# Bounding the number of indirect scatter DMAs in flight while the front block builds the expert slot list

A Trainium2 kernel in raw Bass, reviewed for correctness before it was run.

## The reference

~~~python
import numpy as np
import jax
import jax.numpy as jnp
def _softmax(x, axis=-1):
    return jax.nn.softmax(x, axis=axis)
def _gelu(x):
    return jax.nn.gelu(x, approximate=True)
def _silu(x):
    return jax.nn.silu(x)
def _sigmoid(x):
    return jax.nn.sigmoid(x)
def _layernorm(x, axis=-1, eps=1e-05):
    m = jnp.mean(x, axis=axis, keepdims=True)
    v = jnp.var(x, axis=axis, keepdims=True)
    return (x - m) / jnp.sqrt(v + eps)
def _scatter_add(tgt, idx, src, axis=0):
    return tgt.at[idx].add(src)
def _segment_sum(src, seg, n):
    return jax.ops.segment_sum(src, seg, n)
kernel_name = 'mk_recurrent_d1_jaxref_r4_06ed44'
def setup_inputs(seed: int=0):
    np.random.seed(seed)
    _w = jnp.asarray
    def _L0_attn_setup():
        import jax, jax.numpy as jnp
        import numpy as np
        import math
        B, Q, D = (2, 512, 256)
        H, R = (16, 12)
        DH = D // H
        RHO = 2.0
        MAX_OFFSET = 6.0
        def _split_heads(y):
            b, q, d = y.shape
            return y.reshape(b, q, H, DH).transpose(0, 2, 1, 3)
        def _sample(seq, pos):
            b, h, q, dh = seq.shape
            low = jnp.clip(jnp.floor(pos), 0, q - 1).astype(jnp.int32)
            high = jnp.clip(jnp.ceil(pos), 0, q - 1).astype(jnp.int32)
            frac = (pos - low.astype(pos.dtype))[..., None]
            bi = jnp.arange(b)[:, None, None, None]
            hi = jnp.arange(h)[None, :, None, None]
            gl = seq[bi, hi, low]
            gh = seq[bi, hi, high]
            return gl * (1.0 - frac) + gh * frac
        key = jax.random.key(seed)
        ks = jax.random.split(key, 16)
        s = 0.02
        inp = {'x': jax.random.normal(ks[0], (B, Q, D), dtype=jnp.float32), 'wq': jax.random.normal(ks[1], (D, D), dtype=jnp.float32) * s, 'bq': jnp.zeros((D,), jnp.float32), 'wk': jax.random.normal(ks[2], (D, D), dtype=jnp.float32) * s, 'bk': jnp.zeros((D,), jnp.float32), 'wv': jax.random.normal(ks[3], (D, D), dtype=jnp.float32) * s, 'bv': jnp.zeros((D,), jnp.float32), 'wo': jax.random.normal(ks[4], (D, D), dtype=jnp.float32) * s, 'bo': jnp.zeros((D,), jnp.float32), 'dw_w': jax.random.normal(ks[5], (D, 1, 3), dtype=jnp.float32) * s, 'dw_b': jnp.zeros((D,), jnp.float32), 'pw_w': jax.random.normal(ks[6], (H * R, D), dtype=jnp.float32) * s, 'pw_b': jnp.zeros((H * R,), jnp.float32), 'rel_scale': jnp.asarray(0.1, jnp.float32)}
        return inp
    _L0_attn_in = _L0_attn_setup()
    def _L0_ffn_setup():
        import jax, jax.numpy as jnp
        import numpy as np
        D, H, N, K = (256, 512, 8, 2)
        B, S = (4, 512)
        key = jax.random.key(seed)
        ks = jax.random.split(key, 4)
        x = jax.random.normal(ks[0], (B, S, D), dtype=jnp.float32)
        Wr = jax.random.normal(ks[1], (N, D), dtype=jnp.float32) / np.sqrt(D)
        br = jnp.zeros((N,), jnp.float32)
        Wl1 = jax.random.normal(ks[2], (N, D, 2 * H), dtype=jnp.float32) / np.sqrt(D)
        bl1 = jnp.zeros((N, 2 * H), jnp.float32)
        Wl2 = jax.random.normal(ks[3], (N, H, D), dtype=jnp.float32) / np.sqrt(H)
        bl2 = jnp.zeros((N, D), jnp.float32)
        biases_N = jnp.zeros((N,), jnp.float32)
        return {'x': x, 'Wr': Wr, 'br': br, 'Wl1': Wl1, 'bl1': bl1, 'Wl2': Wl2, 'bl2': bl2, 'biases_N': biases_N}
    _L0_ffn_in = _L0_ffn_setup()
    _d = {'L0_attn_x': _L0_attn_in['x'], 'L0_attn_wq': _L0_attn_in['wq'], 'L0_attn_bq': _L0_attn_in['bq'], 'L0_attn_wk': _L0_attn_in['wk'], 'L0_attn_bk': _L0_attn_in['bk'], 'L0_attn_wv': _L0_attn_in['wv'], 'L0_attn_bv': _L0_attn_in['bv'], 'L0_attn_wo': _L0_attn_in['wo'], 'L0_attn_bo': _L0_attn_in['bo'], 'L0_attn_dw_w': _L0_attn_in['dw_w'], 'L0_attn_dw_b': _L0_attn_in['dw_b'], 'L0_attn_pw_w': _L0_attn_in['pw_w'], 'L0_attn_pw_b': _L0_attn_in['pw_b'], 'L0_attn_rel_scale': _L0_attn_in['rel_scale'], 'L0_ffn_Wr': _L0_ffn_in['Wr'], 'L0_ffn_br': _L0_ffn_in['br'], 'L0_ffn_Wl1': _L0_ffn_in['Wl1'], 'L0_ffn_bl1': _L0_ffn_in['bl1'], 'L0_ffn_Wl2': _L0_ffn_in['Wl2'], 'L0_ffn_bl2': _L0_ffn_in['bl2'], 'L0_ffn_biases_N': _L0_ffn_in['biases_N']}
    _x0 = _d['L0_attn_x']
    _d['L0_attn_x'] = jax.random.normal(jax.random.fold_in(jax.random.key(seed), 1), (2, 4096, 256), dtype=_x0.dtype)
    del _x0
    return _d
def reference(L0_attn_x, L0_attn_wq, L0_attn_bq, L0_attn_wk, L0_attn_bk, L0_attn_wv, L0_attn_bv, L0_attn_wo, L0_attn_bo, L0_attn_dw_w, L0_attn_dw_b, L0_attn_pw_w, L0_attn_pw_b, L0_attn_rel_scale, L0_ffn_Wr, L0_ffn_br, L0_ffn_Wl1, L0_ffn_bl1, L0_ffn_Wl2, L0_ffn_bl2, L0_ffn_biases_N):
    def _L0_attn_ref(x, wq, bq, wk, bk, wv, bv, wo, bo, dw_w, dw_b, pw_w, pw_b, rel_scale):
        import jax, jax.numpy as jnp
        import numpy as np
        import math
        B, Q, D = (2, 512, 256)
        H, R = (16, 12)
        DH = D // H
        RHO = 2.0
        MAX_OFFSET = 6.0
        def _split_heads(y):
            b, q, d = y.shape
            return y.reshape(b, q, H, DH).transpose(0, 2, 1, 3)
        def _sample(seq, pos):
            b, h, q, dh = seq.shape
            low = jnp.clip(jnp.floor(pos), 0, q - 1).astype(jnp.int32)
            high = jnp.clip(jnp.ceil(pos), 0, q - 1).astype(jnp.int32)
            frac = (pos - low.astype(pos.dtype))[..., None]
            bi = jnp.arange(b)[:, None, None, None]
            hi = jnp.arange(h)[None, :, None, None]
            gl = seq[bi, hi, low]
            gh = seq[bi, hi, high]
            return gl * (1.0 - frac) + gh * frac
        b, q, d = x.shape
        q_lin = x @ wq.T + bq
        qh = _split_heads(q_lin)
        kh = _split_heads(x @ wk.T + bk)
        vh = _split_heads(x @ wv.T + bv)
        feat = q_lin.transpose(0, 2, 1)
        dw = jax.lax.conv_general_dilated(feat, dw_w, window_strides=(1,), padding=[(1, 1)], feature_group_count=D, dimension_numbers=('NCH', 'OIH', 'NCH'))
        dw = dw + dw_b[None, :, None]
        g = jax.nn.gelu(dw, approximate=False)
        off = jnp.einsum('od,bdq->boq', pw_w, g) + pw_b[None, :, None]
        off = off.transpose(0, 2, 1).reshape(b, q, H, R).transpose(0, 2, 1, 3)
        off = jnp.tanh(off) * MAX_OFFSET
        base = jnp.arange(q, dtype=x.dtype)[None, None, :, None]
        anchor = jnp.linspace(-RHO, RHO, R, dtype=x.dtype)[None, None, None, :]
        positions = jnp.clip(base + anchor + off, 0.0, q - 1.0)
        sk = _sample(kh, positions)
        sv = _sample(vh, positions)
        scores = jnp.einsum('bhqd,bhqrd->bhqr', qh, sk) / math.sqrt(DH)
        rel = positions - jnp.arange(q, dtype=x.dtype)[None, None, :, None]
        scores = scores - rel_scale * jnp.abs(rel)
        attn = jax.nn.softmax(scores, axis=-1)
        out = jnp.einsum('bhqr,bhqrd->bhqd', attn, sv)
        out = out.transpose(0, 2, 1, 3).reshape(b, q, d)
        return out @ wo.T + bo
    def _L0_ffn_ref(x, Wr, br, Wl1, bl1, Wl2, bl2, biases_N):
        import jax, jax.numpy as jnp
        import numpy as np
        D, H, N, K = (256, 512, 8, 2)
        B, S = (4, 512)
        Bb, Ss, Dd = x.shape
        scores_BSN = jnp.einsum('bsd,nd->bsn', x, Wr) + br
        w_BSN = jax.nn.softmax(scores_BSN, axis=-1)
        _, idx_BSK = jax.lax.top_k(scores_BSN + biases_N[None, None, :], K)
        val_BSK = jnp.take_along_axis(w_BSN, idx_BSK, axis=-1)
        val_BSK = val_BSK / jnp.sum(val_BSK, axis=-1, keepdims=True)
        M = Bb * Ss
        x_MD = x.reshape(M, Dd)
        idx_MK = idx_BSK.reshape(M, K)
        val_MK = val_BSK.reshape(M, K)
        h_NM2H = jnp.einsum('md,ndh->nmh', x_MD, Wl1) + bl1[:, None, :]
        a_NMH, b_NMH = (h_NM2H[..., :H], h_NM2H[..., H:])
        y_NMD = jnp.einsum('nmh,nhd->nmd', jax.nn.silu(a_NMH) * b_NMH, Wl2) + bl2[:, None, :]
        ew_MN = jnp.zeros((M, N), x.dtype)
        ew_MN = ew_MN.at[jnp.arange(M)[:, None], idx_MK].set(val_MK)
        y_MD = jnp.einsum('mn,nmd->md', ew_MN, y_NMD)
        return y_MD.reshape(Bb, Ss, Dd)
    x = L0_attn_x
    xn = _layernorm(x, axis=-1)
    s = _L0_attn_ref(xn, L0_attn_wq, L0_attn_bq, L0_attn_wk, L0_attn_bk, L0_attn_wv, L0_attn_bv, L0_attn_wo, L0_attn_bo, L0_attn_dw_w, L0_attn_dw_b, L0_attn_pw_w, L0_attn_pw_b, L0_attn_rel_scale)
    g = _silu(_L0_ffn_ref(xn, L0_ffn_Wr, L0_ffn_br, L0_ffn_Wl1, L0_ffn_bl1, L0_ffn_Wl2, L0_ffn_bl2, L0_ffn_biases_N))
    x = x + s * g
    return x
_drawn_inputs = setup_inputs
def setup_inputs(seed=0):
    import zlib
    import numpy as np
    out = dict(_drawn_inputs(seed))
    spreads = {'L0_attn_bq': (0.0, 0.8),
     'L0_attn_bk': (0.0, 0.8),
     'L0_attn_bv': (0.0, 0.8),
     'L0_attn_bo': (0.0, 0.342),
     'L0_attn_dw_b': (0.0, 0.8),
     'L0_attn_pw_b': (0.0, 0.8),
     'L0_ffn_br': (0.0, 0.8),
     'L0_ffn_bl1': (0.0, 0.8),
     'L0_ffn_bl2': (0.0, 0.8),
     'L0_ffn_biases_N': (0.0, 0.8)}
    factors = {'L0_attn_wq': 8.0,
     'L0_attn_wk': 8.0,
     'L0_attn_wv': 4.7,
     'L0_attn_wo': 3.979,
     'L0_attn_dw_w': 8.0,
     'L0_attn_pw_w': 8.0}
    for name, (base, spread) in spreads.items():
        noise = np.random.default_rng([zlib.crc32(name.encode()), seed]).standard_normal(out[name].shape)
        drawn = base * np.exp(spread * noise) if base else spread * noise
        out[name] = jnp.asarray(drawn.astype(out[name].dtype))
    for name, factor in factors.items():
        out[name] = (out[name] * factor).astype(out[name].dtype)
    return out
~~~

## The kernel before

This version passed the check below.

Parts that the change does not touch are left out, as marked.

~~~python
from contextlib import ExitStack
import concourse.bass as bass
import numpy as np
from concourse import mybir
P = 128
F32 = mybir.dt.float32
BF16 = mybir.dt.bfloat16
I32 = mybir.dt.int32
U32 = mybir.dt.uint32
ACT = mybir.ActivationFunctionType
ALU = mybir.AluOpType
AX = mybir.AxisListType
ds = bass.ds
BATCH, SEQ, D = 2, 4096, 256
TOKENS = BATCH * SEQ
TILES = TOKENS // P
KC = D // P
HEADS, SAMPLES = 16, 12
DH = D // HEADS
HR = HEADS * SAMPLES
RHO, MAX_OFFSET = 2.0, 6.0
REACH = int(RHO + MAX_OFFSET)
LN_EPS = 1e-5
EXPERTS, HID, TOPK = 8, 512, 2
NB = 3
HC = HID // P
GROUP = 4
GTOK = GROUP * P
GROUPS_PER_SEQ = SEQ // GTOK
SLOT_PAIRS = TOKENS * TOPK // (2 * P) + EXPERTS - 1
PAIR = 2 * P
SLOTS = SLOT_PAIRS * PAIR
LOW = P
HIGH = SLOTS // LOW
LISTED = TOPK * TILES
COUNT_AT = 1
OPEN_AT = 6
ROWS_AHEAD = 4
BAND_SLOTS = 4
MOE_SLOTS = 8
ROW_SLOTS = 10
MOE_AHEAD = 5
XROW = D + EXPERTS
SPARE = PAIR
GSLOTS = 4
STEPS = TILES // GROUP
TH = GROUP * HEADS
PAIRS = TH * SAMPLES
NJ = 2 * REACH + 1
KNOTS = 2 * REACH
SCALE = float(DH) ** -0.5
BATCHED = 4
HSLOTS = 4
LAG = 2
BLOCKS = 4
RB = SAMPLES // BLOCKS
BQ = BLOCKS * TH
BLOCK_KNOTS = KNOTS - BLOCKS
PARTS = BLOCK_KNOTS + 2
SUB = 32
SUBS = P // SUB
KEYS = SUB + 2 * REACH
BAND = HEADS * KEYS
ROWS = 2 * KEYS
HPAIRS = HEADS // 2
HALF = HPAIRS * DH
RG = P // (2 * DH)
SLOPES = P + 2 * REACH - 1
SKEYS = SUB + 2 * REACH - 1
S_ROW = SKEYS * HPAIRS
S_PITCH = S_ROW + HPAIRS
S_BLOCK = SUB * S_ROW
S_TILE = 2 * SUBS * S_BLOCK
SX_SLOTS = 4
VROWS = TOKENS + P
BAND_SKEW = BAND - 1
PLACES = ("half products", "products", "half scores", "scores", "weights 0", "weights 1", "weights 2", "weights 3", "end")
GATES_AT = ((1, 2, 4, 5, 6), (0, 1, 3, 4, 5, 7), (0, 1, 3, 4, 6, 7), (0, 2, 3, 5, 6, 8), (0, 2, 4, 5, 6), (0, 1, 3, 4, 5, 7),
            (0, 1, 3, 4, 6, 7), (0, 2, 3, 4, 6, 7), (0, 2, 4, 5, 6, 8), (1, 3, 4, 5, 7), (0, 1, 3, 4, 6, 7), (0, 2, 3, 4, 6, 7))
EXPONENT_AFTER = (2, 8, 14, 20, 26, 31, 37, 43, 49, 54, 60, 66)
PREPARE_AFTER = (1, 5, 10, 16, 22, 28, 33, 39, 45, 51, 57, 62, 68)
END_EXPONENT_AT = (0, 14, 28, 42)
END_PREPARE_AT = (6, 21)
END_GATE_AT = (5, 9, 13, 17, 22, 25, 29, 33, 37, 41, 45, 49, 53, 56, 58, 60)
UNITS_AT = ({}, {5: 1, 7: 1}, {1: 1, 3: 1, 5: 1, 7: 1}, {1: 1, 3: 1, 6: 1}, {4: 1, 6: 1})
def anchors():
    step = np.arange(SAMPLES, dtype=np.float32) * np.float32(1.0 / (SAMPLES - 1))
    a = np.float32(-RHO) * (np.float32(1) - step) + np.float32(RHO) * step
    a[-1] = RHO
    return [float(v) for v in a]
class Chain:
    def __init__(self, eng, sem, base=0):
        self.eng, self.sem, self.base, self.n = eng, sem, base, 0
    def count(self, ins):
        self.n += 1
        ins.then_inc(self.sem, 1)
    def wait(self):
        self.eng.wait_ge(self.sem, self.base + self.n)
    def __call__(self, ins):
        self.count(ins)
        self.wait()
def front_block(nc, io, dram, keep):
    with ExitStack() as ctx:
        def sb(name, shape, dt=F32):
            return ctx.enter_context(nc.sbuf_tensor(name, shape, dt))
        def ps(name, shape, dt=F32):
            return ctx.enter_context(nc.psum_tensor(name, shape, dt))
        def sem(name):
            return ctx.enter_context(nc.semaphore(name))
        qT, kT, scores = keep["qT"], keep["kT"], keep["scores"]
        TE = [P, TILES, EXPERTS]
        TE_F = TILES * EXPERTS
        GROUP_F = GROUP * D
        stage = sb("stage", [P, 4 * GROUP_F])
        xn = stage[:, 0:2 * GROUP_F].rearrange("p (u a c) -> p u a c", u=2, a=GROUP)
        v = stage[:, 2 * GROUP_F:].rearrange("p (u a c) -> p u a c", u=2, a=GROUP)
        SX_F = SX_SLOTS * (SUBS // 2) * S_ROW
        Sx = stage[:, 4 * GROUP_F - SX_F:].rearrange("p (u s k) -> p u s k", u=SX_SLOTS, s=SUBS // 2)
        slope_mem = keep["slope"][:]
        pos_mem = keep["pos"][:]
        def per_token(mem, i):
            return mem[:, i * TE_F:(i + 1) * TE_F].rearrange("p (t e) -> p t e", e=EXPERTS)
        prod, biased = per_token(slope_mem, 0), per_token(slope_mem, 1)
        expw, is_top = per_token(pos_mem, 0), per_token(pos_mem, 1)
        chosen = [per_token(stage, k) for k in range(TOPK)]
        assert 2 * TE_F <= GROUP_F and 2 * TE_F <= 2 * PAIRS and TOPK * TE_F + SX_F <= 4 * GROUP_F
        wqk = sb("wqk", [P, KC, 2 * D])
        wvr = sb("wvr", [P, KC, D + EXPERTS])
        br_bc = sb("br_bc", [P, EXPERTS])
        bqk_col = sb("bqk_col", [P, 2 * KC])
        zeros = sb("zeros", [P, D])
        stats = sb("stats", [P, GROUP, 6])
        mv = sb("mv", [P, 2, GROUP, 2])
        var = sb("var", [P, 2, GROUP])
        std = sb("std", [P, 2, GROUP])
        rstd = sb("rstd", [P, GROUP])
        sel_bias = sb("sel_bias", [P, EXPERTS])
        e_first = sb("e_first", [P, EXPERTS])
        top = sb("top", [P, TILES])
        count = prod
        upto = biased
        rank = is_top
        zero_te = sb("zero_te", [P, TILES])
        total = sb("total", [P, EXPERTS])
        below = sb("below", [P, P])
        ones = sb("ones", [P, P])
        rows_i = sb("rows_i", [P, EXPERTS], I32)
        rows = sb("rows", [P, EXPERTS])
        ends = sb("ends", [P, EXPERTS])
        start = sb("start", [P, EXPERTS])
        slot = sb("slot", [P, TOPK, TILES])
        tile_row = sb("tile_row", [1, SLOT_PAIRS])
        tile_exp = sb("tile_exp", [1, SLOT_PAIRS])
        list_f = sb("list_f", [P, HIGH])
        spare_i = sb("spare_i", [P, HIGH], I32)
        token_i = sb("token_i", [P, TOPK * TILES], I32)
        slot_i = sb("slot_i", [P, TOPK, TILES], U32)
        high_part = sb("high_part", [P, TOPK, TILES], U32)
        slot_low = sb("slot_low", [P, TOPK * TILES])
        slot_high = sb("slot_high", [P, TOPK * TILES])
        list_row = high_part[:].rearrange("p k t -> p (k t)")
        dw_w = sb("dw_w", [P, KC, 3])
        dw_b = sb("dw_b", [P, KC])
        pw_w = sb("pw_w", [P, KC, HR])
        pw_b = sb("pw_b", [P, HR])
        anchor = sb("anchor", [P, HEADS, SAMPLES])
        base_i = sb("base_i", [P, SEQ // P], I32)
        base = sb("base", [P, SEQ // P])
        conv = sb("conv", [P, 2, KC, GTOK])
        x_slots = [slope_mem, pos_mem[:, 0:GROUP_F]] + [
            conv[:, u].rearrange("p c q -> p (c q)") for u in range(2)]
        off = sb("off", [P, 2, GROUP, HR])
        pos = sb("pos", [P, 2, GROUP, HR])
        bias_in = pos[0:EXPERTS].rearrange("p u a c -> p (u a c)")[:, 0:2 * D]
        bias_part = sb("bias_part", [EXPERTS, NB, 2 * D], BF16)
        head_i = sb("head_i", [P, 1], I32)
        head_f = sb("head_f", [P, 1])
        head_mask = sb("head_mask", [P, 2])
        qm = sb("qm", [P, 2, KC, 2 * SUBS, 2, SUB])
        pS = ps("pS", [P, RG, 512])
        pQK = ps("pQK", [P, KC, GTOK])
        pOff = ps("pOff", [P, 512])
        pCount = ps("pCount", [P, 2 * EXPERTS])
        weights_in = sem("weights_in")
        bias_loaded = sem("bias_loaded")
        bias_zeroed = sem("bias_zeroed")
        bias_chain = sem("bias_chain")
        bias_stored = sem("bias_stored")
        zeros_set = sem("zeros_set")
        pads_set = sem("pads_set")
        consts = sem("consts")
        x_loaded = [sem(f"x_loaded{u}") for u in range(ROWS_AHEAD)]
        xn_ready = sem("xn_ready")
        xn_stored = [sem(f"xn_stored{u}") for u in range(2)]
        var_ready = sem("var_ready")
        std_ready = sem("std_ready")
        xT_done = sem("xT_done")
        xnT_ready = sem("xnT_ready")
        vr_done = sem("vr_done")
        v_ready = sem("v_ready")
        r_ready = sem("r_ready")
        v_stored = [sem(f"v_stored{u}") for u in range(2)]
        ln_chain = sem("ln_chain")
        qk_done = sem("qk_done")
        qk_ready = sem("qk_ready")
        k_sloped = sem("k_sloped")
        mask_set = sem("mask_set")
        qm_ready = sem("qm_ready")
        s_done = sem("s_done")
        s_ready = sem("s_ready")
        sx_stored = [sem(f"sx_stored{u}") for u in range(SX_SLOTS)]
        conv_chain = sem("conv_chain")
        conv_done = sem("conv_done")
        gel_ready = sem("gel_ready")
        off_done = sem("off_done")
        off_ready = sem("off_ready")
        tanh_ready = sem("tanh_ready")
        base_ready = sem("base_ready")
        pos_chain = sem("pos_chain")
        pos_ready = sem("pos_ready")
        pos_stored = [sem(f"pos_stored{u}") for u in range(2)]
        route_chain = sem("route_chain")
        exp_in = sem("exp_in")
        exp_out = sem("exp_out")
        gates_ready = sem("gates_ready")
        gates_stored = sem("gates_stored")
        totals_ready = sem("totals_ready")
        prefix_ready = sem("prefix_ready")
        list_set = sem("list_set")
        list_rows = sem("list_rows")
        scattered = sem("scattered")
        list_loaded = sem("list_loaded")
        TAIL = VROWS - TOKENS - REACH
        HALVES = SUBS // 2
        WEIGHTS = 16 * 7
        ROUTE_WEIGHTS = WEIGHTS + 16 * 5
        CONSTS = 8
        def qcol(n):
            return n * GTOK + 2 * (n // GROUPS_PER_SEQ) + 1
        def kcol(n):
            return REACH + n * GTOK + n // GROUPS_PER_SEQ
        def base_of(n, a):
            c = n % GROUPS_PER_SEQ * GROUP + a
            return base[:, c:c + 1]
        def x_in(n):
            return x_slots[n % ROWS_AHEAD].rearrange("p (a c) -> p a c", a=GROUP)
        def rows_of(n):
            return slice(n * GTOK, (n + 1) * GTOK)
        block = ctx.enter_context(nc.Block())
        @block.sync
        def _(sp):
            def load_x(n):
                sp.dma_start(x_in(n), io["x"][rows_of(n), :].rearrange("(a p) c -> p a c", p=P)).then_inc(
                    x_loaded[n % ROWS_AHEAD], 16)
            def store_xn(n):
                sp.wait_ge(xn_ready, n + 1)
                sp.dma_start(dram["xn"][rows_of(n), 0:D].rearrange("(a p) c -> p a c", p=P), xn[:, n % 2]).then_inc(
                    xn_stored[n % 2], 16)
            def store_v(n):
                sp.wait_ge(v_ready, 2 * n + 2)
                sp.dma_start(dram["v"][REACH + n * GTOK:REACH + (n + 1) * GTOK, :].rearrange("(a p) c -> p a c", p=P),
                             v[:, n % 2]).then_inc(v_stored[n % 2], 16)
            def store_s(n, a):
                sp.wait_ge(s_ready, n * GROUP + a + 1)
                sp.dma_start(bass.AP(dram["S"].tensor, (n * GROUP + a) * S_TILE, [[S_ROW, P], [4 * S_BLOCK, HALVES], [1, S_ROW]]),
                             Sx[:, a]).then_inc(sx_stored[a], 16)
            def store_pos(n):
                sp.wait_ge(pos_ready, n + 1)
                sp.dma_start(dram["pos"][rows_of(n), :].rearrange("(a p) c -> p a c", p=P), pos[:, n % 2]).then_inc(
                    pos_stored[n % 2], 16)
            def load_opening():
                sp.wait_ge(list_rows, 1)
                for u in range(SX_SLOTS):
                    sp.wait_ge(sx_stored[u], 16)
                sp.wait_ge(pos_stored[0], 16)
                for to, rows in keep["slopes_in"](0):
                    sp.dma_start(to, rows).then_inc(keep["s_loaded"], 16)
                for at, loaded in ((keep["posn"], keep["posn_loaded"]), (keep["posw"], keep["pos_loaded"])):
                    sp.dma_start(at.rearrange("p (a c) -> p a c", a=GROUP),
                                 dram["pos"][rows_of(0), :].rearrange("(a p) c -> p a c", p=P)).then_inc(loaded, 16)
            load_x(0)
            load_x(1)
            load_x(2)
            load_x(3)
            sp.dma_start(bias_in[:, 0:D], io["b_l2"]).then_inc(bias_loaded, 16)
            sp.wait_ge(bias_zeroed, 1)
            sp.dma_start(bias_in[0:1, D:], io["b_o"][None, :]).then_inc(bias_loaded, 16)
            for n in range(STEPS):
                store_xn(n)
                if n + ROWS_AHEAD < STEPS:
                    load_x(n + ROWS_AHEAD)
                if n > 0:
                    store_v(n - 1)
                if n == 1:
                    sp.dma_start(sel_bias[:], io["sel_bias"].partition_broadcast(P)).then_inc(weights_in, 16)
                    sp.dma_start(dw_w[:], io["dw_w"].rearrange("(k p) n -> p k n", p=P)).then_inc(weights_in, 16)
                    sp.dma_start(dw_b[:], io["dw_b"].rearrange("(k p) -> p k", p=P),
                                 allow_slow_non_contiguous=True).then_inc(weights_in, 16)
                    sp.dma_start(pw_w[:], io["pw_wT"].rearrange("(k p) n -> p k n", p=P)).then_inc(weights_in, 16)
                    sp.dma_start(pw_b[:], io["pw_b"].partition_broadcast(P)).then_inc(weights_in, 16)
            store_v(STEPS - 1)
            sp.wait_ge(bias_chain, 2 * NB - 1)
            sp.dma_start(dram["bias"].rearrange("k e n -> e k n"), bias_part[:]).then_inc(bias_stored, 16)
            for n in range(STEPS):
                for a in range(GROUP):
                    store_s(n, a)
                    if a == 1 and n >= 2:
                        store_pos(n - 2)
                if n == OPEN_AT:
                    load_opening()
            store_pos(STEPS - 2)
            store_pos(STEPS - 1)
            sp.wait_ge(pads_set, 16 * 9)
            sp.wait_ge(bias_stored, 16)
            for u in range(2):
                sp.wait_ge(xn_stored[u], 16 * (STEPS // 2))
                sp.wait_ge(v_stored[u], 16 * (STEPS // 2))
                sp.wait_ge(pos_stored[u], 16 * (STEPS // 2))
            for u in range(SX_SLOTS):
                sp.wait_ge(sx_stored[u], 16 * STEPS)
        @block.gpsimd
        def _(pool):
            nc.gpsimd.memset(zeros[:], 0.0).then_inc(zeros_set, 1)
            nc.gpsimd.memset(keep["ident"][:], 0.0).then_inc(zeros_set, 1)
            pool.wait_ge(zeros_set, 2)
            nc.gpsimd.affine_select(out=keep["ident"][:], in_=keep["ident"][:], compare_op=ALU.not_equal, fill=1.0,
                                    base=0, pattern=[[-1, P]], channel_multiplier=1).then_inc(zeros_set, 1)
            for row, rows in ((0, REACH), (REACH + TOKENS, TAIL)):
                pool.dma_start(dram["v"][row:row + rows, :], zeros[0:rows, :]).then_inc(pads_set, 16)
            nc.gpsimd.memset(ones[:], 1.0).then_inc(consts, 1)
            pool.wait_ge(consts, 1)
            nc.gpsimd.affine_select(out=below[:], in_=ones[:], compare_op=ALU.is_gt, fill=0.0, base=0,
                                    pattern=[[1, P]], channel_multiplier=-1).then_inc(consts, 1)
            nc.gpsimd.iota(rows_i[:], pattern=[[-1, EXPERTS]], base=EXPERTS, channel_multiplier=0).then_inc(consts, 1)
            nc.gpsimd.iota(base_i[:], pattern=[[P, SEQ // P]], base=0, channel_multiplier=1).then_inc(consts, 1)
            nc.gpsimd.iota(keep["tile_exp"][:], pattern=[[PAIR, SLOT_PAIRS]], base=0, channel_multiplier=0).then_inc(consts, 1)
            nc.gpsimd.iota(head_i[:], pattern=[[0, 1]], base=0, channel_multiplier=1).then_inc(consts, 1)
            nc.gpsimd.iota(spare_i[:].rearrange("p (n s) -> p n s", s=2), pattern=[[0, HIGH // 2], [P, 2]], base=0,
                           channel_multiplier=1).then_inc(consts, 1)
            nc.gpsimd.iota(token_i[:].rearrange("p (k t) -> p k t", k=TOPK), pattern=[[0, TOPK], [P, TILES]], base=-TOKENS,
                           channel_multiplier=1).then_inc(consts, 1)
            pool.wait_ge(consts, CONSTS)
            pool.dma_start(dram["list"].rearrange("(p n) o -> p (n o)", p=P), spare_i[:]).then_inc(list_set, 16)
            pool.wait_ge(gates_ready, 1)
            for q in range(4):
                some = slice(q * TILES // 4, (q + 1) * TILES // 4)
                pool.dma_start(dram["xn"][0:TOKENS].rearrange("(t p) c -> p t c", p=P)[:, some, D:], scores[:, some]).then_inc(gates_stored, 16)
            pool.wait_ge(list_set, 16)
            pool.wait_ge(list_rows, 1)
            def scatter(some):
                for c in some:
                    nc.gpsimd.indirect_dma_start(
                        out=dram["list"], out_offset=bass.IndirectOffsetOnAxis(ap=list_row[:, c:c + 1], axis=0),
                        in_=token_i[:, c:c + 1], in_offset=None).then_inc(scattered, 16)
            def clear_moe(q):
                pool.wait_ge(pos_ready, 3 * q + 3)
                some = slice(q * TILES // 4, (q + 1) * TILES // 4)
                pool.dma_start(dram["moe"][0:TOKENS].rearrange("(t p) c -> p t c", p=P)[:, some],
                               zeros[:, None, :].broadcast_to([P, TILES // 4, D])).then_inc(pads_set, 16)
            for q in range(4):
                scatter(range(q * LISTED // 4, min((q + 1) * LISTED // 4, LISTED - 8)))
                clear_moe(q)
            scatter(range(LISTED - 8, LISTED))
            pool.dma_start(dram["moe"][TOKENS:, :].rearrange("(s p) c -> p s c", p=P), zeros[:, None, :].broadcast_to([P, 2, D])).then_inc(pads_set, 16)
            pool.dma_start(dram["xn"][TOKENS:, 0:D].rearrange("(s p) c -> p s c", p=P), zeros[:, None, :].broadcast_to([P, 2, D])).then_inc(pads_set, 16)
            pool.dma_start(dram["xn"][TOKENS:, D:].rearrange("(s p) c -> p s c", p=P),
                           zeros[:, None, 0:EXPERTS].broadcast_to([P, 2, EXPERTS])).then_inc(pads_set, 16)
            pool.wait_ge(scattered, 16 * LISTED)
            pool.dma_start(spare_i[:], dram["list"].rearrange("(p n) o -> p (n o)", p=P)).then_inc(list_loaded, 16)
            pool.wait_ge(gates_stored, 16 * 4)
        @block.scalar
        def _(act):
            act.dma_start(wvr[:], io["w_vrT"].rearrange("(k p) n -> p k n", p=P)).then_inc(weights_in, 16)
            act.dma_start(wqk[:, :, 0:D], io["w_qkT"].rearrange("(k p) n -> p k n", p=P)[:, :, 0:D]).then_inc(weights_in, 16)
            act.dma_start(wqk[:, :, D:], io["w_qkT"].rearrange("(k p) n -> p k n", p=P)[:, :, D:]).then_inc(weights_in, 16)
            act.dma_start(keep["rel"][:], io["rel_scale"].partition_broadcast(P)).then_inc(weights_in, 16)
            act.dma_start(keep["b1"][:], io["b_l1T"].rearrange("e p c -> p e c")).then_inc(weights_in, 16)
            act.dma_start(br_bc[:], io["b_r"].partition_broadcast(P)).then_inc(weights_in, 16)
            act.dma_start(bqk_col[:], io["b_qk"].rearrange("(k p) -> p k", p=P),
                          allow_slow_non_contiguous=True).then_inc(weights_in, 16)
            def root(n):
                act.wait_ge(var_ready, n + 1)
                nc.scalar.activation(std[:, n % 2], var[:, n % 2], ACT.Sqrt).then_inc(std_ready, 1)
            def evacuate_x(n):
                act.wait_ge(xT_done, n + 1)
                nc.scalar.activation(qT[:, :, qcol(n):qcol(n) + GTOK], pQK[:], ACT.Identity).then_inc(xnT_ready, 1)
            def evacuate_v(n):
                if n >= 2:
                    act.wait_ge(v_stored[n % 2], 16 * (n // 2))
                for b in range(2):
                    act.wait_ge(vr_done, 2 * n + b + 1)
                    nc.scalar.activation(v[:, n % 2, 2 * b:2 * b + 2], pS[:, 2 * b:2 * b + 2, 0:D],
                                         ACT.Identity).then_inc(v_ready, 1)
                nc.scalar.activation(scores[:, n * GROUP:(n + 1) * GROUP, :], pS[:, :, D:D + EXPERTS],
                                     ACT.Identity).then_inc(r_ready, 1)
            def evacuate_k(m):
                for c in range(KC):
                    act.wait_ge(qk_done, 2 * KC * m + c + 1)
                    nc.scalar.activation(kT[:, c, kcol(m):kcol(m) + GTOK], pQK[:, c], ACT.Identity,
                                         bias=bqk_col[:, KC + c:KC + c + 1]).then_inc(qk_ready, 1)
            def evacuate_q(m):
                act.wait_ge(qk_done, 2 * KC * (m + 1))
                for c in range(KC):
                    nc.scalar.activation(qT[:, c, qcol(m):qcol(m) + GTOK], pQK[:, c], ACT.Identity,
                                         bias=bqk_col[:, c:c + 1]).then_inc(qk_ready, 1)
            def mask_q(n, h):
                act.wait_ge(qk_ready, 2 * KC * (n + 1))
                if n > 0:
                    act.wait_ge(s_done, (n - 1) * GROUP + 2 * h + 2)
                col = qcol(n) + h * 2 * P
                for f in range(2):
                    nc.scalar.activation(qm[:, h, :, :, f], qT[:, :, col:col + 2 * P].rearrange("p c (s r) -> p c s r", r=SUB),
                                         ACT.Identity, scale=head_mask[:, f:f + 1]).then_inc(qm_ready, 1)
            def evacuate_s(n, a):
                N = n * GROUP + a
                act.wait_ge(s_done, N + 1)
                if N == 0:
                    for u in range(2):
                        act.wait_ge(v_stored[u], 16 * (STEPS // 2))
                if n > 0:
                    act.wait_ge(sx_stored[a], 16 * n)
                for s in range(HALVES):
                    ins = nc.scalar.activation(
                        Sx[:, a, s].rearrange("p (k c g) -> p k c g", c=KC, g=RG),
                        pS[:, :, 0:KC * HALVES * SKEYS].rearrange("p g (c s k) -> p s k c g", c=KC, s=HALVES)[:, s],
                        ACT.Identity)
                ins.then_inc(s_ready, 1)
            def gelu(n):
                act.wait_ge(conv_done, n + 1)
                nc.scalar.activation(conv[:, n % 2], conv[:, n % 2], ACT.Gelu).then_inc(gel_ready, 1)
            def bases(n):
                if n >= 2:
                    act.wait_ge(pos_stored[n % 2], 16 * (n // 2))
                for a in range(GROUP):
                    ins = nc.scalar.activation(pos[:, n % 2, a], anchor[:].rearrange("p h r -> p (h r)"), ACT.Identity,
                                               bias=base_of(n, a))
                ins.then_inc(base_ready, 1)
            def tanh(n):
                act.wait_ge(off_ready, 2 * n + 2)
                nc.scalar.activation(off[:, n % 2], off[:, n % 2], ACT.Tanh).then_inc(tanh_ready, 1)
            root(0)
            root(1)
            evacuate_x(0)
            for n in range(STEPS):
                if n + 2 < STEPS:
                    root(n + 2)
                if n + 1 < STEPS:
                    evacuate_x(n + 1)
                evacuate_v(n)
            act.wait_ge(weights_in, ROUTE_WEIGHTS)
            act.wait_ge(mask_set, 1)
            for m in range(2):
                evacuate_k(m)
                evacuate_q(m)
                if m == 0:
                    mask_q(0, 0)
            for n in range(STEPS):
                more = n + 2 < STEPS
                evacuate_s(n, 0)
                mask_q(n, 1)
                if more:
                    evacuate_k(n + 2)
                evacuate_s(n, 1)
                if n + 1 < STEPS:
                    mask_q(n + 1, 0)
                if more:
                    evacuate_q(n + 2)
                if n == STEPS - 1:
                    gelu(n)
                evacuate_s(n, 2)
                if n < STEPS - 1:
                    gelu(n)
                else:
                    bases(n - 1)
                    tanh(n - 1)
                evacuate_s(n, 3)
                if n == 0:
                    act.wait_ge(exp_in, 1)
                    nc.scalar.activation(expw, prod, ACT.Exp).then_inc(exp_out, 1)
                elif n < STEPS - 1:
                    bases(n - 1)
                    tanh(n - 1)
            bases(STEPS - 1)
            tanh(STEPS - 1)
        @block.tensor
        def _(pe):
            def transposes(n):
                pe.wait_ge(xn_ready, n + 1)
                if n > 0:
                    pe.wait_ge(xnT_ready, n)
                for a in range(GROUP):
                    for c in range(KC):
                        tr = nc.tensor.transpose(pQK[:, c, a * P:(a + 1) * P], xn[:, n % 2, a, c * P:(c + 1) * P],
                                                 keep["ident"][:])
                tr.then_inc(xT_done, 1)
            def values(n):
                pe.wait_ge(xnT_ready, n + 1)
                if n > 0:
                    pe.wait_ge(r_ready, n)
                for b in range(2):
                    if n > 0:
                        pe.wait_ge(v_ready, 2 * (n - 1) + b + 1)
                    for a in range(2 * b, 2 * b + 2):
                        for c in range(KC):
                            mm = nc.tensor.matmul(pS[:, a, 0:D + EXPERTS], qT[:, c, qcol(n) + a * P:qcol(n) + (a + 1) * P],
                                                  wvr[:, c], start=(c == 0), stop=(c == KC - 1))
                    mm.then_inc(vr_done, 1)
            def project(m, o):
                for c in range(KC):
                    if m == 0 and o == 0:
                        pe.wait_ge(xnT_ready, STEPS)
                    else:
                        pe.wait_ge(qk_ready, 2 * KC * m + KC * o + c + 1 - KC)
                    first = (1 - o) * D + c * P
                    for k in range(KC):
                        mm = nc.tensor.matmul(pQK[:, c], wqk[:, k, first:first + P], qT[:, k, qcol(m):qcol(m) + GTOK],
                                              start=(k == 0), stop=(k == KC - 1))
                    mm.then_inc(qk_done, 1)
            def head_scores(n, a):
                N = n * GROUP + a
                pe.wait_ge(qm_ready, (2 * n + a // 2 + 1) * 2)
                pe.wait_ge(k_sloped, min(n + 2, STEPS))
                if N == 0:
                    pe.wait_ge(v_ready, 2 * STEPS)
                    pe.wait_ge(r_ready, STEPS)
                else:
                    pe.wait_ge(s_ready, N)
                for c in range(KC):
                    for s in range(SUBS):
                        col = (c * HALVES + s // 2) * SKEYS
                        key = kcol(n) - REACH + a * P + s * SUB
                        for g in range(RG):
                            rows = slice(2 * DH * g, 2 * DH * (g + 1))
                            mm = nc.tensor.matmul(pS[s % 2 * 2 * SUB:(s % 2 + 1) * 2 * SUB, g, col:col + SKEYS],
                                                  qm[rows, a // 2, c, a % 2 * SUBS + s].rearrange("p f r -> p (f r)"),
                                                  kT[rows, c, key:key + SKEYS], start=True, stop=True)
                mm.then_inc(s_done, 1)
            def offsets(n, h):
                pe.wait_ge(gel_ready, n + 1)
                if 2 * n + h > 0:
                    pe.wait_ge(off_ready, 2 * n + h)
                for a in range(2):
                    tok = (2 * h + a) * P
                    for c in range(KC):
                        mm = nc.tensor.matmul(pOff[:, a * HR:(a + 1) * HR], conv[:, n % 2, c, tok:tok + P], pw_w[:, c],
                                              start=(c == 0), stop=(c == KC - 1))
                mm.then_inc(off_done, 1)
            def count_tokens():
                pe.wait_ge(totals_ready, 1)
                pe.wait_ge(consts, 2)
                nc.tensor.matmul(pCount[:, 0:EXPERTS], below[:], total[:], start=True, stop=True)
                nc.tensor.matmul(pCount[:, EXPERTS:2 * EXPERTS], ones[:], total[:], start=True, stop=True).then_inc(
# ... lines 553 to 589 left out
        def _(dve):
            V = nc.vector
# ... lines 592 to 651 left out
            EDGES = (0, GROUPS_PER_SEQ - 1)
# ... lines 653 to 793 left out
def mix_block(nc, io, dram, keep):
    with ExitStack() as ctx:
        def sb(name, shape, dt=F32):
            return ctx.enter_context(nc.sbuf_tensor(name, shape, dt))
        def ps(name, shape, dt=F32):
            return ctx.enter_context(nc.psum_tensor(name, shape, dt))
        def sem(name):
            return ctx.enter_context(nc.semaphore(name))
        W2_F, W1_F, HID_F = HC * EXPERTS * D, 2 * KC * 2 * HID, HSLOTS * HC * PAIR
        ACT_F, XS_F, YS_F = 2 * HC * PAIR, 2 * 2 * XROW, 2 * 2 * D
        MOE_F, UNIT_F = TILES * D, GROUP * D
        LATE_F = 2 * SUBS * D
# ... lines 806 to 840 left out
        G = gslope[:, :, 1:KNOTS + 1]
# ... lines 842 to 912 left out
        LAST = STEPS - 1
        BATCHES = KNOTS // BATCHED
        CHAIN = 5 + 7 + 2 * BATCHES + 2
        BY_SP = STEPS - 4
# ... lines 917 to 1336 left out
        def _(dve):
            V = nc.vector
# ... lines 1339 to 1486 left out
def build(nc, io):
    dram = {
        "xn": nc.dram_tensor("xn_rows", [TOKENS + SPARE, XROW], F32).ap(),
        "S": nc.dram_tensor("S_rows", [TILES, S_TILE], F32).ap(),
        "v": nc.dram_tensor("v_rows", [VROWS, D], F32).ap(),
        "pos": nc.dram_tensor("pos_rows", [TOKENS, HR], F32).ap(),
        "moe": nc.dram_tensor("moe_rows", [TOKENS + SPARE, D], F32).ap(),
        "list": nc.dram_tensor("slot_list", [SLOTS, 1], I32).ap(),
        "bias": nc.dram_tensor("bias_parts", [NB, EXPERTS, 2 * D], BF16).ap(),
        "band": nc.dram_tensor("band_rows", [TOKENS, BAND], F32).ap(),
    }
    with ExitStack() as ctx:
        def sb(name, shape, dt=F32):
            return ctx.enter_context(nc.sbuf_tensor(name, shape, dt))
# ... lines 1501 to 1512 left out
        for name in ("s_loaded", "posn_loaded", "pos_loaded"):
            keep[name] = ctx.enter_context(nc.semaphore(name))
# ... lines 1515 to 1519 left out
        with nc.sbuf_tensor("scores", [P, TILES, EXPERTS], F32) as scores, \
                nc.sbuf_tensor("qT", [P, KC, BATCH * (SEQ + 2)], F32) as qT, \
                nc.sbuf_tensor("kT", [P, KC, TOKENS + 1 + 2 * REACH], F32) as kT:
# ... lines 1523 to 1525 left out
def kernel(**inputs):
# ... lines 1527 to 1554 left out
    io = {k: nc.dram_tensor(f"in_{k}", v.shape, F32, kind="ExternalInput").ap() for k, v in arrays.items()}
    io["out"] = nc.dram_tensor("out", (TOKENS, D), F32, kind="ExternalOutput").ap()
# ... lines 1557 to 1560 left out
~~~

## The change

The front block scatters token numbers into the DRAM slot list with 128 indirect DMAs issued from the GpSimd queue. The change limits how many are outstanding: before scatter `c` is issued, the queue waits on `scattered` until only a small window, `SCATTERS_OPEN = 2`, remains open. The final wait for all scatters and the read-back of the list stay as they were.

~~~diff
--- before.py
+++ after.py
@@ -34,8 +34,9 @@
 HIGH = SLOTS // LOW
 LISTED = TOPK * TILES
 COUNT_AT = 1
 OPEN_AT = 6
+SCATTERS_OPEN = 2
 ROWS_AHEAD = 4
 BAND_SLOTS = 4
 MOE_SLOTS = 8
 ROW_SLOTS = 10
@@ -348,8 +349,10 @@
             pool.wait_ge(list_set, 16)
             pool.wait_ge(list_rows, 1)
             def scatter(some):
                 for c in some:
+                    if c >= SCATTERS_OPEN:
+                        pool.wait_ge(scattered, 16 * (c - SCATTERS_OPEN + 1))
                     nc.gpsimd.indirect_dma_start(
                         out=dram["list"], out_offset=bass.IndirectOffsetOnAxis(ap=list_row[:, c:c + 1], axis=0),
                         in_=token_i[:, c:c + 1], in_offset=None).then_inc(scattered, 16)
             def clear_moe(q):
~~~

## The check

The check is the build for the chip, then a run in the instruction-level simulator with its race detector on. The run must end, and the outputs must be finite and agree with the reference within bounds. The ways it can end:

A. it passes
B. a data race: two accesses to the same memory (SBUF, PSUM or DRAM) that nothing orders, a PSUM bank conflict among them
C. a semaphore race: a wait that different increments can meet, or an increment or clear that is not ordered with a wait and can change what the wait sees
D. deadlock or hang: instructions wait on each other for ever, whether the build finds the cycle, the simulator stops, or the run times out
E. NaN or inf turns up in an output or on the way
F. wrong values: finite, but they differ from the reference by more than the check allows
G. a read of memory that was never written or still holds another tile's data, or an access out of bounds
H. the build refuses the kernel: no space, an operand or instruction that the hardware rules do not allow, or a check of the builder such as low-precision accumulation
I. the chip stops the program with an error

## The review, before the run

**What changed.** `LISTED = TOPK * TILES = 2 * 64 = 128`. For `c >= 2`, Pool now runs `pool.wait_ge(scattered, 16 * (c - SCATTERS_OPEN + 1))`, that is `16 * (c - 1)`, before it issues scatter `c`. Each scatter still does `.then_inc(scattered, 16)`.

**Hang.** Before scatter `c`, the scatters `0..c-1` have been issued and will bring `scattered` to `16 * c`. The wait asks for `16 * (c - 1)`, so it is always reachable.
- The ranges are 0–31, 32–63, 64–95, 96–119 and 120–127. They are contiguous, so `c` equals the number already issued.
- `clear_moe(q)` waits for `pos_ready` at 3, 6, 9 and 12. No shown step of the position path waits for a scatter.
- The last wait, `16 * LISTED = 2048`, is unchanged and matches 128 increments of 16. No cycle found.

**Data in the list.**
- The prefill of `dram["list"]` is ordered by `pool.wait_ge(list_set, 16)`, and the indices by `pool.wait_ge(list_rows, 1)`.
- The read-back into `spare_i` follows the full wait for 2048. `spare_i` as the prefill source is released by `list_set`.
- `token_i` is written before `pool.wait_ge(consts, CONSTS)`. CONSTS is 8: one memset, one affine_select and six iotas.
- The scatters were mutually unordered before and passed. The new waits add no access and remove no order, so no new data race, wrong value or stale read is expected.

**The semaphore itself.** This is the doubtful place. All 128 scatters share one semaphore, and the old code read it only at its full total, where the identity of the increments cannot matter. The new code reads it at intermediate totals while more than one DMA is open.
- At `c = 2` the wait is for 16. Scatters 0 and 1 are both in flight and nothing orders their completion. Scatter 0 alone, scatter 1 alone, or part of each can meet the wait.
- At `c = 3` the wait is for 32. The total can come from any two of scatters 0, 1 and 2, or from partial counts of all three. The same holds at every later `c`.

The Trainium skill's page "DMA: Bandwidth & Descriptors" says that a DMA's sixteen increments come from engines that finish independently. It says two DMAs in flight on one semaphore can meet a wait meant for the first, and it asks for one semaphore per in-flight slot. Issue from a single queue does not give completion order.

The wait therefore does not establish that scatter `c - 2` has finished, which a window of two needs. No later data access depends on that identity, so the values should survive. A detector that checks semaphore use has an ambiguous wait to report regardless of the values.

**How the rest of the kernel treats this.** The shown code never takes an intermediate reading with several unordered DMAs on one semaphore.
- `x_loaded` has four semaphores, `sx_stored` four, and `xn_stored`, `v_stored` and `pos_stored` two each, indexed by slot.
- `gates_stored`, `pads_set` and the old `scattered` are awaited only at their full totals.
- `load_opening` waits for `sx_stored[u]` at 16 when more increments exist. Those stores are already chained by `act.wait_ge(sx_stored[a], 16 * n)` and by `s_ready`, so one is open at a time.
- `consts` is read part-way, at 1 and 2, but its increments come from compute instructions of one engine.

**Build, space, numerics.** The change adds a Python constant and waits on an existing semaphore. No operand, shape, dtype, PSUM bank or SBUF allocation changes.

**Least trusted place.** The partial wait on `scattered` inside `scatter`, first reached at `c = 2`. What remains open is whether the detector treats DMAs of one GpSimd queue as completing in order. The per-slot semaphores on the SP queue suggest it does not.

Chances: A 0.19, B 0.03, C 0.72, D 0.02, E 0.005, F 0.01, G 0.01, H 0.01, I 0.005.

Forecast: C

## The result

The version failed with a semaphore race.

~~~text
SemaphoreRace: Pool (I-366) waits for semaphore $159 scattered >= 16, which can be met by Pool (I-360) (incremented it to 16) and also by Pool (I-363) (incremented it to 32): on hardware the wait may pass after either.
~~~

## The repair

A later version passed the same check. Against the failing version:

~~~diff
--- before.py
+++ after.py
@@ -223,19 +223,19 @@
         route_chain = sem("route_chain")
         exp_in = sem("exp_in")
         exp_out = sem("exp_out")
         gates_ready = sem("gates_ready")
         gates_stored = sem("gates_stored")
         totals_ready = sem("totals_ready")
         prefix_ready = sem("prefix_ready")
         list_set = sem("list_set")
         list_rows = sem("list_rows")
-        scattered = sem("scattered")
+        scattered = [sem(f"scattered{u}") for u in range(SCATTERS_OPEN)]
         list_loaded = sem("list_loaded")
         TAIL = VROWS - TOKENS - REACH
         HALVES = SUBS // 2
         WEIGHTS = 16 * 7
         ROUTE_WEIGHTS = WEIGHTS + 16 * 5
         CONSTS = 8
         def qcol(n):
             return n * GTOK + 2 * (n // GROUPS_PER_SEQ) + 1
         def kcol(n):
@@ -345,36 +345,37 @@
             pool.wait_ge(gates_ready, 1)
             for q in range(4):
                 some = slice(q * TILES // 4, (q + 1) * TILES // 4)
                 pool.dma_start(dram["xn"][0:TOKENS].rearrange("(t p) c -> p t c", p=P)[:, some, D:], scores[:, some]).then_inc(gates_stored, 16)
             pool.wait_ge(list_set, 16)
             pool.wait_ge(list_rows, 1)
             def scatter(some):
                 for c in some:
                     if c >= SCATTERS_OPEN:
-                        pool.wait_ge(scattered, 16 * (c - SCATTERS_OPEN + 1))
+                        pool.wait_ge(scattered[c % SCATTERS_OPEN], 16 * (c // SCATTERS_OPEN))
                     nc.gpsimd.indirect_dma_start(
                         out=dram["list"], out_offset=bass.IndirectOffsetOnAxis(ap=list_row[:, c:c + 1], axis=0),
-                        in_=token_i[:, c:c + 1], in_offset=None).then_inc(scattered, 16)
+                        in_=token_i[:, c:c + 1], in_offset=None).then_inc(scattered[c % SCATTERS_OPEN], 16)
             def clear_moe(q):
                 pool.wait_ge(pos_ready, 3 * q + 3)
                 some = slice(q * TILES // 4, (q + 1) * TILES // 4)
                 pool.dma_start(dram["moe"][0:TOKENS].rearrange("(t p) c -> p t c", p=P)[:, some],
                                zeros[:, None, :].broadcast_to([P, TILES // 4, D])).then_inc(pads_set, 16)
             for q in range(4):
                 scatter(range(q * LISTED // 4, min((q + 1) * LISTED // 4, LISTED - 8)))
                 clear_moe(q)
             scatter(range(LISTED - 8, LISTED))
             pool.dma_start(dram["moe"][TOKENS:, :].rearrange("(s p) c -> p s c", p=P), zeros[:, None, :].broadcast_to([P, 2, D])).then_inc(pads_set, 16)
             pool.dma_start(dram["xn"][TOKENS:, 0:D].rearrange("(s p) c -> p s c", p=P), zeros[:, None, :].broadcast_to([P, 2, D])).then_inc(pads_set, 16)
             pool.dma_start(dram["xn"][TOKENS:, D:].rearrange("(s p) c -> p s c", p=P),
                            zeros[:, None, 0:EXPERTS].broadcast_to([P, 2, EXPERTS])).then_inc(pads_set, 16)
-            pool.wait_ge(scattered, 16 * LISTED)
+            for u in range(SCATTERS_OPEN):
+                pool.wait_ge(scattered[u], 16 * (LISTED // SCATTERS_OPEN))
             pool.dma_start(spare_i[:], dram["list"].rearrange("(p n) o -> p (n o)", p=P)).then_inc(list_loaded, 16)
             pool.wait_ge(gates_stored, 16 * 4)
         @block.scalar
         def _(act):
             act.dma_start(wvr[:], io["w_vrT"].rearrange("(k p) n -> p k n", p=P)).then_inc(weights_in, 16)
             act.dma_start(wqk[:, :, 0:D], io["w_qkT"].rearrange("(k p) n -> p k n", p=P)[:, :, 0:D]).then_inc(weights_in, 16)
             act.dma_start(wqk[:, :, D:], io["w_qkT"].rearrange("(k p) n -> p k n", p=P)[:, :, D:]).then_inc(weights_in, 16)
             act.dma_start(keep["rel"][:], io["rel_scale"].partition_broadcast(P)).then_inc(weights_in, 16)
             act.dma_start(keep["b1"][:], io["b_l1T"].rearrange("e p c -> p e c")).then_inc(weights_in, 16)
~~~

## Why

**The fault.** The two added lines are at fault: `if c >= SCATTERS_OPEN:` and `pool.wait_ge(scattered, 16 * (c - SCATTERS_OPEN + 1))`. They read a running total on one semaphore that all 128 scatters share, while two scatters may be open.

**How the message comes about.** The threshold `16 * (c - SCATTERS_OPEN + 1)` with `SCATTERS_OPEN = 2` equals 16 only at `c = 2`, so the reported wait `scattered >= 16` is the first one. In code order, scatters 0 and 1 come before it, neither with a wait on `scattered` in front, and each adds 16. Scatter 2 comes after the wait. The only increments that can reach the wait are therefore those of scatters 0 and 1.

The message names exactly two: I-360, which brought the semaphore to 16, and I-363, which brought it to 32. Nothing orders their completion, so either can be the one that lets the wait pass. The wait cannot say which of the two scatters is finished.

The same arithmetic holds later. Before scatter `c`, up to `16 * c` increments may arrive and the wait asks for `16 * (c - 1)`. The 16 missing ones need not belong to scatter `c - 1`. At `c = 127` the wait is for 2016 out of a possible 2032. The tool reported the first wait; no run shows what it would have said of the others.

The final `pool.wait_ge(scattered, 16 * LISTED)` is not part of the fault. It asks for 2048, the sum of all 128 increments, so every one of them is needed. The version before the change had this wait alone and passed.

**The repair.** Three edits work together:
- `scattered` becomes a list of `SCATTERS_OPEN` semaphores.
- Scatter `c` increments `scattered[c % SCATTERS_OPEN]`.
- The wait becomes `pool.wait_ge(scattered[c % SCATTERS_OPEN], 16 * (c // SCATTERS_OPEN))`.

At `c = 2` the wait is for 16 on slot 0, where only scatter 0 has been issued. At `c = 3` it is for 16 on slot 1, where only scatter 1 has been issued. At `c = 127` it is for `16 * 63 = 1008` on slot 1, where scatters 1, 3, …, 125 are 63 in number.

Each wait now asks for everything issued so far on its semaphore, so no other increment can stand in. The next increment of that slot is issued only after the wait.

The new final loop waits for `16 * 64 = 1024` on each slot. It is needed because the total is now split in two. It preserves the full wait before the list is read back; it does not itself remove the ambiguity.

This is a cure and not only silence. The waits now establish that scatter `c - 2` has finished, so at most two are open. Every line of the repair belongs to it.

**What is not settled.** The runs do not show why the window was wanted or whether it costs time. `SCATTERS_OPEN = 1` with the single semaphore would also make each wait ask for all issued increments (not run).

## On a chip

The window need not be kept: the Trainium skill's page "DMA: Bandwidth & Descriptors" says that a DMA's sixteen increments arrive from engines that finish independently, so 16 could be reached with both scatters still open and a third would then be issued. No wrong data follows from the shown code, because the list is read back only after all 2048 increments and the unbounded version passed the check; no run here shows what a wider window would do on a chip.

## The review in hindsight

The review named the fault and its first place. The deciding step was to put the number of scatters already issued beside the threshold: "At `c = 2` the wait is for 16. Scatters 0 and 1 are both in flight and nothing orders their completion." That is the tool's message, down to the value 16 and the two increments that can meet it.

It also kept the data question apart from the semaphore question. The list stays safe through the wait for 2048, and the ambiguous wait is reported all the same.

Its one open point, whether DMAs of a single GpSimd queue count as completing in order, is answered by the run for a wait on one semaphore that both raise: there they do not. The review had read this rightly from the per-slot semaphores elsewhere in the kernel.

## What to carry to other kernels

When a change adds a throttle on DMAs, compare each threshold with the increments already issued on that semaphore. If the threshold is lower than that sum and more than one DMA may be open, the wait does not say which of them finished. Give each in-flight slot its own semaphore and wait for all that was issued on it. A final wait for the full total can be sound while every partial wait on the same semaphore is ambiguous, even where no data depends on the difference.
